# A change to a kernel

A Trainium2 kernel in Tile for eight cores. Each change is traced through the code before it is run; then its result is given, and at the end why.

## The inputs

From the reference program:

~~~python
kernel_name = 'mk_decoder_preln_d1_seqx_r8_8033e1'
~~~

The reference program's inputs, by name, type and shape, before any split over the cores:

~~~text
x: bfloat16 [8, 256, 128]
ctx_1024: bfloat16 [8, 1601, 128]
fside_BxS2_0: bfloat16 [8, 1601]
L0_attn_WQ_w: bfloat16 [128, 128]
L0_attn_WQ_b: bfloat16 [128]
L0_attn_WK_w: bfloat16 [128, 128]
L0_attn_WK_b: bfloat16 [128]
L0_attn_WV_w: bfloat16 [128, 128]
L0_attn_WV_b: bfloat16 [128]
L0_attn_Wo_w: bfloat16 [128, 128]
L0_attn_Wo_b: bfloat16 [128]
L0_xattn_wq: bfloat16 [128, 128]
L0_xattn_bq: bfloat16 [128]
L0_xattn_wk: bfloat16 [128, 128]
L0_xattn_bk: bfloat16 [128]
L0_xattn_wv: bfloat16 [128, 128]
L0_xattn_bv: bfloat16 [128]
L0_xattn_wo: bfloat16 [128, 128]
L0_xattn_bo: bfloat16 [128]
L0_ffn_gate_w: bfloat16 [8, 128]
L0_ffn_w_gate: bfloat16 [8, 128, 256]
L0_ffn_w_up: bfloat16 [8, 128, 256]
L0_ffn_w_down: bfloat16 [8, 256, 128]
~~~

## The kernel

This version passes the check below.

~~~python
import numpy as np
import ml_dtypes
from concourse import mybir, bass
BF = mybir.dt.bfloat16
F16 = mybir.dt.float16
F32 = mybir.dt.float32
ENG = mybir.EngineType
ALU = mybir.AluOpType
ACT = mybir.ActivationFunctionType
SCALE = float(1.0 / np.sqrt(8.0))
SHIFT = 24.0
NEG = -60000.0
B8 = ("core_a", "core_b", "hbm")
def input_shard_spec():
    return {
        "x": (B8, None, None),
        "ctx_1024": (B8, None, None),
        "fside_BxS2_0": (B8, None),
    }
def _tables():
    d = np.arange(128)
    j = d % 8
    perm = np.zeros((128, 128), np.float32)
    for e in range(128):
        if e % 8 < 4:
            perm[e + 4, e] = -1.0
        else:
            perm[e - 4, e] = 1.0
    eye = np.eye(128, dtype=np.float32)
    freq = 1.0 / 10000.0 ** (2.0 * np.arange(4) / 8.0)
    ang = freq[j % 4][:, None] * np.arange(256)[None, :]
    rowm = (d // 32)[:, None] == np.arange(4)[None, :]
    f32 = np.concatenate([np.cos(ang), np.sin(ang), rowm], 1).astype(np.float32)
    mask = np.where(d[:, None] > d[None, :], NEG, 0.0)
    hm = ((d // 8) % 4)[:, None, None] == np.arange(4)[None, :, None]
    hm = np.broadcast_to(hm, (128, 4, 128)).reshape(128, 512)
    hind = (d // 8)[:, None] == np.arange(16)[None, :]
    bm = d[:, None] == np.arange(16)[None, :]
    f16 = np.concatenate([eye, perm, mask, hm, hind, bm], 1).astype(np.float16)
    return f32, f16, eye.astype(ml_dtypes.bfloat16)
def kernel(tc, ins, outs):
    nc = tc.nc
    out = outs[0]
    V, S, T, G = nc.vector, nc.scalar, nc.tensor, nc.gpsimd
    t32, t16, tbf = _tables()
    d32 = nc.inline_tensor(t32, name="kt32")
    d16 = nc.inline_tensor(t16, name="kt16")
    dbf = nc.inline_tensor(tbf, name="ktbf")
    with (
        tc.sbuf_pool(name="const", bufs=1) as cp,
        tc.sbuf_pool(name="work", bufs=2) as wp,
        tc.sbuf_pool(name="pp", bufs=6) as pp,
        tc.psum_pool(name="ps", bufs=1) as ps,
    ):
        def big():
            return ps.tile([128, 1024], F32, name="big", tag="big", bufs=3)
        def small():
            return ps.tile([128, 512], F32, name="misc", tag="misc", bufs=1)
        def new_acc():
            return ps.tile([128, 512], F32, name="acc", tag="acc", bufs=1)
        ctxm = tc.manual_schedule(engines={ENG.PE, ENG.Activation, ENG.DVE, ENG.Pool, ENG.SP})
        ctxm.__enter__()
        def load(name, src, shape, eng=None, dt=BF):
            t = cp.tile(shape, dt, name=name)
            (eng or nc.sync).dma_start(out=t[:], in_=src)
            return t
        def row(n):
            return ins[n][:].rearrange("(o p) -> o p", o=1)
        def tl(name, shape, dt=F32):
            return cp.tile(shape, dt, name=name)
        tiny = tl("tiny", [128, 2])
        V.memset(tiny[:], 0.0)
        zt = tl("zt", [128, 512], F16)
        G.memset(zt[:], 0.0)
        nhalf = tl("nhalf", [128, 1])
        G.memset(nhalf[:], -0.5)
        S.activation(tiny[:, 1:2], tiny[:, 0:1], ACT.Exp)
        x_sb = tl("x_sb", [128, 2, 128], BF)
        xin = ins["x"][0].rearrange("(c p) d -> p c d", p=128)
        nc.sync.dma_start(out=x_sb[:, 0, :], in_=xin[:, 0, :])
        tb = tl("tb", [128, t16.shape[1]], F16)
        nc.sync.dma_start(out=tb[:, 0:256], in_=d16[:, 0:256])
        vecA = tl("vecA", [2, 128], BF)
        G.dma_start(out=vecA[0:1, :], in_=row("L0_attn_WQ_b"))
        G.dma_start(out=vecA[1:2, :], in_=row("L0_attn_WK_b"))
        WK = load("WK", ins["L0_attn_WK_w"][:, :], [128, 128])
        WQ = load("WQ", ins["L0_attn_WQ_w"][:, :], [128, 128])
        cs = load("cs", d32[:, :], [128, 516], dt=F32)
        nc.sync.dma_start(out=x_sb[:, 1, :], in_=xin[:, 1, :])
        nc.sync.dma_start(out=tb[:, 256:], in_=d16[:, 256:])
        WV = load("WV", ins["L0_attn_WV_w"][:, :], [128, 128])
        ctx = ins["ctx_1024"][0]
        ctxn = tl("ctxn", [128, 13, 128], BF)
        vecB = tl("vecB", [4, 128], BF)
        nc.sync.dma_start(out=ctxn[:, 0:12, :], in_=ctx[0:1536, :].rearrange("(p t) d -> p t d", t=12))
        for i, n in enumerate(["L0_attn_WV_b", "L0_xattn_bk"]):
            nc.sync.dma_start(out=vecB[i : i + 1, :], in_=row(n))
        Wo = load("Wo", ins["L0_attn_Wo_w"][:, :], [128, 128])
        IB = load("IB", dbf[:, :], [128, 128])
        wk = load("wk", ins["L0_xattn_wk"][:, :], [128, 128])
        for i, n in enumerate(["L0_xattn_bq", "L0_xattn_bv"]):
            nc.gpsimd.dma_start(out=vecB[2 + i : 3 + i, :], in_=row(n))
        ro1 = load("ro1", row("L0_attn_Wo_b"), [1, 128])
        wq = load("wq", ins["L0_xattn_wq"][:, :], [128, 128])
        wv = load("wv", ins["L0_xattn_wv"][:, :], [128, 128])
        wo = load("wo", ins["L0_xattn_wo"][:, :], [128, 128])
        ro2 = load("ro2", row("L0_xattn_bo"), [1, 128])
        nc.sync.dma_start(out=ctxn[0:65, 12, :], in_=ctx[1536:1601, :])
        gw = load("gw", ins["L0_ffn_gate_w"][:, :], [8, 128])
        wg = load("wg", ins["L0_ffn_w_gate"].rearrange("e d f -> d e f"), [128, 8, 256])
        wu = load("wu", ins["L0_ffn_w_up"].rearrange("e d f -> d e f"), [128, 8, 256])
        wd = load("wd", ins["L0_ffn_w_down"].rearrange("e (p t) d -> p e t d", t=2), [128, 8, 2, 128])
        I16, PERM, MASK = tb[:, 0:128], tb[:, 128:256], tb[:, 256:384]
        HM3 = tb[:, 384:896].rearrange("p (i q) -> p i q", i=4)
        HIND, BM = tb[:, 896:912], tb[:, 912:928]
        COS, SIN, ROWM = cs[:, 0:256], cs[:, 256:512], cs[:, 512:516]
        def warm(n, cols=512, tag=big):
            p = tag()
            for _ in range(n):
                T.matmul(out=p[:, 0:cols], lhsT=zt[:, 0:128], rhs=zt[:, 0:cols], start=True, stop=True, skip_group_check=True)
        warm(5, tag=new_acc)
        wl = tl("wl", [128, 14], BF)
        fs = ins["fside_BxS2_0"]
        G.dma_start(out=wl[:, 0:12], in_=fs[0, 0:1536].rearrange("(p t) -> p t", t=12))
        G.dma_start(out=wl[0:64, 12:13], in_=fs[0, 1536:1600].rearrange("(p o) -> p o", o=1))
        etile = tl("etile", [128, 8])
        G.memset(etile[:], float(np.e))
        vself = tl("vself", [128, 2, 16, 10], F16)
        V.memset(vself[:, :, :, 8:10], 1.0)
        nshift = tl("nshift", [128, 1])
        V.memset(nshift[:], -SHIFT)
        ones = tl("ones", [128, 128], BF)
        V.memset(ones[:], 1.0)
        KP = tl("KP", [128, 2, 128], BF)
        K13 = tl("K13", [128, 128], BF)
        VP = tl("VP", [128, 8, 2, 9], BF)
        def ln_stats(src, tag):
            mv = wp.tile([128, 2], F32, name="mv" + tag, tag="mv", bufs=3)
            st = wp.tile([128, 6], F32, name="st" + tag, tag="st")
            V.bn_stats(out=st[:], in_=src)
            V.bn_aggr(out=mv[:], in_=st[:])
            r2 = wp.tile([128, 1], F32, name="r2" + tag, tag="r2", bufs=3)
            V.tensor_scalar(out=mv[:, 1:2], in0=mv[:, 1:2], scalar1=1e-5, scalar2=None, op0=ALU.add)
            G.tensor_tensor(out=r2[:], in0=mv[:, 1:2], in1=nhalf[:], op=ALU.pow)
            return mv, r2
        def ln_apply(src, mv, r2, tag):
            xn = wp.tile([128, 128], F16, name="xn" + tag, tag="xn")
            V.tensor_scalar(out=xn[:], in0=src, scalar1=mv[:, 0:1], scalar2=r2[:], op0=ALU.subtract, op1=ALU.mult)
            return xn
        def transpose_to(dst, src, eng=None):
            p = ps.tile([128, 128], F16, name="tp", tag="misc", bufs=1)
            T.transpose(out=p[:], in_=src, identity=I16)
            if eng is S:
                S.copy(out=dst, in_=p[:])
            else:
                V.tensor_copy(out=dst, in_=p[:])
        WT = tl("WT", [128, 640], BF)
        xnT = tl("xnT", [128, 256], F16)
        bqk = tl("bqk", [128, 2], BF)
        colB = tl("colB", [128, 4])
        ln = [None, None]
        ln[0] = ln_stats(x_sb[:, 0, :], "a0")
        wt = big()
        T.matmul(out=wt[:, 0:256], lhsT=WK[:], rhs=tb[:, 0:256], start=True, stop=True)
        T.matmul(out=wt[:, 256:512], lhsT=WQ[:], rhs=tb[:, 0:256], start=True, stop=True)
        S.copy(out=WT[:, 0:512], in_=wt[:, 0:512])
        m = small()
        T.matmul(out=m[:, 0:2], lhsT=vecA[0:2, :], rhs=I16[0:2, 0:2], start=True, stop=True)
        xn = [None, None]
        xn[0] = ln_apply(x_sb[:, 0, :], *ln[0], "a0")
        V.tensor_copy(out=bqk[:], in_=m[:, 0:2])
        ln[1] = ln_stats(x_sb[:, 1, :], "a1")
        prs = [None, None]
        def qkv_T(c):
            transpose_to(xnT[:, c * 128 : (c + 1) * 128], xn[c][:])
        def qkv_bias(c):
            pr = prs[c] = big()
            for i, (mat, b) in enumerate([(I16, 1), (I16, 0), (PERM, 1), (PERM, 0)]):
                o = (i // 2) * 512 + (i % 2) * 128
                T.matmul(out=pr[:, o : o + 128], lhsT=mat, rhs=bqk[:, b : b + 1].to_broadcast([128, 128]), start=i % 2 == 0, stop=False, skip_group_check=True)
        def qkv_proj(c):
            pr = prs[c]
            cc = slice(c * 128, (c + 1) * 128)
            for i, w in enumerate([0, 2, 1, 3]):
                o = (i // 2) * 512 + (i % 2) * 128
                T.matmul(out=pr[:, o : o + 128], lhsT=WT[:, w * 128 : (w + 1) * 128], rhs=xnT[:, cc], start=False, stop=True, skip_group_check=True)
        rope = tl("rope", [128, 2, 2, 128], F16)
        Qc = [tl(f"qc{c}", [128, 4, 128], F16) for c in range(2)]
        def qkv_rope(c):
            cc = slice(c * 128, (c + 1) * 128)
            pr = prs[c]
            ta = wp.tile([128, 2, 128], F32, name="ta")
            tb2 = wp.tile([128, 2, 128], F32, name="tb2")
            cb = COS[:, cc].unsqueeze(1).to_broadcast([128, 2, 128])
            sb = SIN[:, cc].unsqueeze(1).to_broadcast([128, 2, 128])
            V.tensor_tensor(out=ta[:], in0=pr[:, 0:256].rearrange("p (i q) -> p i q", i=2), in1=cb, op=ALU.mult)
            V.tensor_tensor(out=tb2[:], in0=pr[:, 512:768].rearrange("p (i q) -> p i q", i=2), in1=sb, op=ALU.mult)
            V.tensor_tensor(out=rope[:, c], in0=ta[:], in1=tb2[:], op=ALU.add)
            V.tensor_tensor(out=Qc[c][:], in0=rope[:, c, 1, :].unsqueeze(1).to_broadcast([128, 4, 128]), in1=HM3, op=ALU.mult)
        def qkv_v(c):
            vp = small()
            T.matmul(out=vp[:, 0:128], lhsT=xnT[:, c * 128 : (c + 1) * 128], rhs=WT[:, 512:640], start=True, stop=True)
            S.copy(out=vself[:, c, :, 0:8], in_=vp[:, 0:128].rearrange("p (h j) -> p h j", h=16))
        def s_mask(sc):
            for u in range(2):
                T.matmul(out=sc[:, u * 512 : (u + 1) * 512], lhsT=I16, rhs=MASK.unsqueeze(1).to_broadcast([128, 4, 128]), start=True, stop=False)
        def s_scores(sc, c, kt, half):
            for u in range(2):
                r = slice(64 * half + 32 * u, 64 * half + 32 * u + 32)
                T.matmul(out=sc[:, u * 512 : (u + 1) * 512], lhsT=rope[r, kt, 0, :], rhs=Qc[c][r].rearrange("p i q -> p (i q)"), start=kt != c, stop=True)
        def s_exp(sc):
            P = pp.tile([128, 1024], BF, name="P", tag="P")
            S.activation(P[:], sc[:], ACT.Exp, scale=SCALE, bias=nshift[:])
            return P
        def s_av(acc, P, kt, half, first):
            for hh in range(8):
                h = half * 8 + hh
                T.matmul(out=acc[:, h * 10 : h * 10 + 10], lhsT=P[:, hh * 128 : (hh + 1) * 128], rhs=vself[:, kt, h, :], start=first and hh == 0, stop=True, skip_group_check=True)
        xb = tl("xb", [128, 2, 128])
        bo2 = tl("bo2", [128, 128])
        WoT = tl("WoT", [128, 128], BF)
        x1 = tl("x1", [128, 2, 128])
        x2 = tl("x2", [128, 2, 128])
        xb2 = tl("xb2", [128, 2, 128])
        yc = [tl(f"y{c}", [128, 128], BF) for c in range(2)]
        every = [tl(f"every{c}", [128, 8, 128], BF) for c in range(2)]
        def exchange(c):
            with tc.collective(replica_groups=[list(range(8))], shared_outs=[every[c][:]], sems=1) as cc:
                (recv,) = cc.sems
                cc.remote_dma_broadcast_einops(every[c][:], yc[c][:], remote_sem=recv, repeat="R p f -> S p R f")
                cc.wait_inc(recv, 16, acquire=[every[c][:]])
            nc.sync.dma_start(out=out[:, c * 128 : (c + 1) * 128, :].rearrange("r p f -> p r f"), in_=every[c][:])
        QX = [tl(f"qx{c}", [128, 4, 128], F16) for c in range(2)]
        QU = [tl(f"qu{c}", [128, 128], F16) for c in range(2)]
        okt = tl("okt", [128, 4, 2, 16])
        def fin(acc, w, base, wT, dst, tag, k):
            st = {}
            def f1():
                r = wp.tile([128, 16], F32, name="rc" + tag, tag="rc")
                a3 = acc[:, 0 : 16 * w].rearrange("p (h j) -> p h j", h=16)
                V.reciprocal(out=r[:], in_=a3[:, :, 8])
                at = st["at"] = wp.tile([128, 16, 8], F16, name="at" + tag, tag="at")
                V.tensor_tensor(out=at[:], in0=a3[:, :, 0:8], in1=r[:].unsqueeze(2).to_broadcast([128, 16, 8]), op=ALU.mult)
                st["r"] = r
            def f2():
                st["aT"] = wp.tile([128, 128], F16, name="aT" + tag, tag="aT")
                transpose_to(st["aT"][:], st["at"][:].rearrange("p h j -> p (h j)"))
            def f3():
                o = small()
                T.matmul(out=o[:, 0:128], lhsT=st["aT"][:], rhs=wT, start=True, stop=True)
                V.tensor_tensor(out=dst, in0=base, in1=o[:, 0:128], op=ALU.add)
            return [f1, f2, f3]
        def to_q(c):
            st = {}
            def q1():
                st["ln"] = ln_stats(x1[:, c, :], f"b{c}")
            def q2():
                st["xn"] = ln_apply(x1[:, c, :], *st["ln"], f"b{c}")
            def xb_():
                G.tensor_tensor(out=xb2[:, c, :], in0=x1[:, c, :], in1=bo2[:], op=ALU.add)
            def q3():
                st["xT"] = wp.tile([128, 128], F16, name="x1T", tag="x1T")
                transpose_to(st["xT"][:], st["xn"][:])
            def q4():
                q = small()
                T.matmul(out=q[:, 0:128], lhsT=wq[:], rhs=st["xT"][:], start=True, stop=True)
                V.tensor_scalar(out=QU[c][:], in0=q[:, 0:128], scalar1=colB[:, 2:3], scalar2=None, op0=ALU.add)
                V.tensor_tensor(out=QX[c][:], in0=QU[c][:].unsqueeze(1).to_broadcast([128, 4, 128]), in1=HM3, op=ALU.mult)
            return [q1, q2, q3, q4, xb_]
        ctxT = tl("ctxT", [128, 14, 128], BF)
        KTr = tl("KTr", [128, 14, 128], BF)
        KTM = tl("KTM", [128, 4, 1536], BF)
        VX = tl("VX", [128, 12, 16, 9], BF)
        V13 = tl("V13", [128, 16, 9], BF)
        wf = tl("wf", [128, 14])
        gwT = tl("gwT", [128, 8], BF)
        def kv(b, ev=None, tag="misc"):
            cT = ctxT[:, b * 4 : b * 4 + 4, :].rearrange("p t k -> p (t k)")
            kr = KTr[:, b * 4 : b * 4 + 4, :].rearrange("p t k -> p (t k)")
            def k1():
                p = ps.tile([128, 4, 128], BF, name="ctp", tag=tag, bufs=1)
                for t in range(4):
                    T.transpose(out=p[:, t, :], in_=ctxn[:, b * 4 + t, :], identity=IB[:])
                V.tensor_copy(out=ctxT[:, b * 4 : b * 4 + 4, :], in_=p[:])
            def k2():
                p = ps.tile([128, 512], F32, name="kvp", tag=tag, bufs=1)
                T.matmul(out=p[:], lhsT=wk[:], rhs=cT, start=True, stop=True)
                if ev is S:
                    S.activation(kr, p[:], ACT.Identity, bias=colB[:, 1:2])
                else:
                    V.tensor_scalar(out=kr, in0=p[:], scalar1=colB[:, 1:2], scalar2=None, op0=ALU.add)
            def km(g, eng):
                def f():
                    o = KTM[:, g, b * 512 : (b + 1) * 512]
                    if eng is V:
                        V.tensor_scalar(out=o, in0=kr, scalar1=ROWM[:, g : g + 1], scalar2=None, op0=ALU.mult)
                    else:
                        G.tensor_scalar(out=o, in0=kr, scalar1=ROWM[:, g : g + 1], scalar2=1.0, op0=ALU.mult, op1=ALU.mult)
                return f
            def k3():
                p = ps.tile([128, 512], F32, name="kvp", tag=tag, bufs=1)
                for t in range(4):
                    T.matmul(out=p[:, t * 128 : (t + 1) * 128], lhsT=ctxT[:, b * 4 + t, :], rhs=wv[:], start=True, stop=True, skip_group_check=True)
                V.tensor_tensor(
                    out=VX[:, b * 4 : b * 4 + 4, :, 0:8], in0=p[:].rearrange("p (t h j) -> p t h j", t=4, h=16),
                    in1=wf[:, b * 4 : b * 4 + 4].unsqueeze(2).unsqueeze(3).to_broadcast([128, 4, 16, 8]), op=ALU.mult,
                )
            return k1, k2, km, k3
        def kv_tail():
            st = {}
            def t1():
                p = ps.tile([128, 128], BF, name="ctp2", tag="misc", bufs=1)
                T.transpose(out=p[:, 0:65], in_=ctxn[0:65, 12, :], identity=IB[0:65, 0:65])
                V.tensor_copy(out=ctxT[:, 12, :].rearrange("p (s k) -> p s k", s=2), in_=p[:, 0:64].unsqueeze(1).to_broadcast([128, 2, 64]))
                V.tensor_copy(out=ctxT[:, 13, :], in_=p[:, 64:65].to_broadcast([128, 128]))
            def t2():
                p = small()
                T.matmul(out=p[:, 0:65], lhsT=wk[:], rhs=ctxT[:, 12:14, :].rearrange("p t k -> p (t k)")[:, 64:129], start=True, stop=True)
                V.tensor_scalar(out=KTr[:, 12, 0:65], in0=p[:, 0:65], scalar1=colB[:, 1:2], scalar2=None, op0=ALU.add)
                for pr_ in range(2):
                    for s_ in range(2):
                        g = pr_ + 2 * s_
                        G.tensor_copy(out=KP[32 * g : 32 * g + 32, pr_, 64 * s_ : 64 * s_ + 64], in_=KTr[32 * g : 32 * g + 32, 12, 0:64])
                V.tensor_scalar(out=K13[:, 0:16], in0=HIND, scalar1=KTr[:, 12, 64:65], scalar2=None, op0=ALU.mult)
            def t3():
                p = small()
                for t in (12, 13):
                    T.matmul(out=p[:, (t - 12) * 128 : (t - 11) * 128], lhsT=ctxT[:, t, :], rhs=wv[:], start=True, stop=True, skip_group_check=True)
                T.matmul(out=p[:, 256:264], lhsT=gw[:], rhs=I16[0:8, 0:8], start=True, stop=True, skip_group_check=True)
                p3 = p[:, 0:256].rearrange("p (t h j) -> p t h j", t=2, h=16)
                V.tensor_scalar(out=VP[0:64, :, 0, 0:8], in0=p3[0:64, 0, 0:8, :], scalar1=wf[0:64, 12:13], scalar2=None, op0=ALU.mult)
                V.tensor_scalar(out=VP[64:128, :, 1, 0:8], in0=p3[64:128, 0, 8:16, :], scalar1=wf[64:128, 12:13], scalar2=None, op0=ALU.mult)
                V.scalar_tensor_tensor(out=V13[:, :, 0:8], in0=p3[:, 1, :, :], scalar=wf[:, 13:14], in1=BM.unsqueeze(2).to_broadcast([128, 16, 8]), op0=ALU.mult, op1=ALU.mult)
                V.tensor_copy(out=gwT[:], in_=p[:, 256:264])
            return [t1, t2, t3]
        G.dma_start(out=wl[64:128, 12:13], in_=fs[0, 1536:1600].rearrange("(p o) -> p o", o=1))
        G.dma_start(out=wl[:, 13:14], in_=fs[0:1, 1600:1601].to_broadcast([128, 1]))
        G.memset(KP[:], 0.0)
        G.memset(K13[:], 0.0)
        G.memset(VP[:], 0.0)
        def rope_a(c):
            cc = slice(c * 128, (c + 1) * 128)
            ta = wp.tile([128, 2, 128], F32, name="ta")
            V.tensor_tensor(out=ta[:], in0=prs[c][:, 0:256].rearrange("p (i q) -> p i q", i=2), in1=COS[:, cc].unsqueeze(1).to_broadcast([128, 2, 128]), op=ALU.mult)
            return ta
        def rope_b(c, ta):
            cc = slice(c * 128, (c + 1) * 128)
            tb2 = wp.tile([128, 2, 128], F32, name="tb2")
            V.tensor_tensor(out=tb2[:], in0=prs[c][:, 512:768].rearrange("p (i q) -> p i q", i=2), in1=SIN[:, cc].unsqueeze(1).to_broadcast([128, 2, 128]), op=ALU.mult)
            return tb2
        def rope_c(c, ta, tb2):
            V.tensor_tensor(out=rope[:, c], in0=ta[:], in1=tb2[:], op=ALU.add)
            V.tensor_tensor(out=Qc[c][:], in0=rope[:, c, 1, :].unsqueeze(1).to_broadcast([128, 4, 128]), in1=HM3, op=ALU.mult)
        def rope_a(c):
            cc = slice(c * 128, (c + 1) * 128)
            ta = wp.tile([128, 2, 128], F32, name="ta")
            V.tensor_tensor(out=ta[:], in0=prs[c][:, 0:256].rearrange("p (i q) -> p i q", i=2), in1=COS[:, cc].unsqueeze(1).to_broadcast([128, 2, 128]), op=ALU.mult)
            return ta
        def rope_b(c):
            cc = slice(c * 128, (c + 1) * 128)
            tb2 = wp.tile([128, 2, 128], F32, name="tb2")
            V.tensor_tensor(out=tb2[:], in0=prs[c][:, 512:768].rearrange("p (i q) -> p i q", i=2), in1=SIN[:, cc].unsqueeze(1).to_broadcast([128, 2, 128]), op=ALU.mult)
            return tb2
        def rope_c(c, ta, tb2):
            V.tensor_tensor(out=rope[:, c], in0=ta[:], in1=tb2[:], op=ALU.add)
        def rope_d(c):
            V.tensor_tensor(out=Qc[c][:], in0=rope[:, c, 1, :].unsqueeze(1).to_broadcast([128, 4, 128]), in1=HM3, op=ALU.mult)
        def vproj(c, eng):
            vp = small()
            T.matmul(out=vp[:, 0:128], lhsT=xnT[:, c * 128 : (c + 1) * 128], rhs=WT[:, 512:640], start=True, stop=True)
            eng(out=vself[:, c, :, 0:8], in_=vp[:, 0:128].rearrange("p (h j) -> p h j", h=16))
        warm(8, 128, tag=new_acc)
        qkv_T(0)
        qkv_bias(0)
        qkv_proj(0)
        xn[1] = ln_apply(x_sb[:, 1, :], *ln[1], "a1")
        ta0 = rope_a(0)
        T.matmul(out=wt[:, 512:640], lhsT=WV[:], rhs=I16, start=True, stop=True, skip_group_check=True)
        S.copy(out=WT[:, 512:640], in_=wt[:, 512:640])
        sc0 = [big(), big()]
        s_mask(sc0[0])
        vproj(0, S.copy)
        s_mask(sc0[1])
        qkv_T_ps = ps.tile([128, 128], F16, name="tp", tag="misc", bufs=1)
        T.transpose(out=qkv_T_ps[:], in_=xn[1][:], identity=I16)
        tb0 = rope_b(0)
        rope_c(0, ta0, tb0)
        rope_d(0)
        V.tensor_copy(out=xnT[:, 128:256], in_=qkv_T_ps[:])
        for h in range(2):
            s_scores(sc0[h], 0, 0, h)
        P0 = [s_exp(sc0[h]) for h in range(2)]
        qkv_bias(1)
        qkv_proj(1)
        m = small()
        T.matmul(out=m[:, 0:4], lhsT=vecB[0:4, :], rhs=I16[0:4, 0:4], start=True, stop=True)
        ta1 = rope_a(1)
        tb1 = rope_b(1)
        V.tensor_copy(out=colB[:], in_=m[:, 0:4])
        bvr = tl("bvr", [128, 2, 128], BF)
        G.tensor_tensor(out=bvr[:, 0, :], in0=ones[:], in1=colB[:, 0:1].to_broadcast([128, 128]), op=ALU.mult)
        G.tensor_tensor(out=bvr[:, 1, :], in0=ones[:], in1=colB[:, 3:4].to_broadcast([128, 128]), op=ALU.mult)
        rope_c(1, ta1, tb1)
        m = small()
        T.matmul(out=m[:, 0:128], lhsT=Wo[:], rhs=I16, start=True, stop=True)
        V.tensor_copy(out=WoT[:], in_=m[:, 0:128])
        rope_d(1)
        acc = new_acc()
        s1 = [(0, 0), (0, 1), (1, 0), (1, 1)]
        sc1 = [None] * 4
        P1 = [None] * 4
        def sc_alloc(i):
            sc1[i] = big()
            if s1[i][0] == 1:
                s_mask(sc1[i])
        def sc_emit(i):
            kt, h = s1[i]
            s_scores(sc1[i], 1, kt, h)
        kb0 = kv(0, S, "acc")
        sc_alloc(0)
        sc_alloc(2)
        s_av(acc, P0[0], 0, 0, True)
        m = small()
        T.matmul(out=m[:, 0:128], lhsT=ones[0:1, :], rhs=ro1[:], start=True, stop=False)
        T.matmul(out=m[:, 0:128], lhsT=bvr[:, 0, :], rhs=WoT[:], start=False, stop=True)
        s_av(acc, P0[1], 0, 1, False)
        sc_emit(0)
        P1[0] = s_exp(sc1[0])
        f0 = fin(acc, 10, xb[:, 0, :], WoT[:], x1[:, 0, :], "s0", 0)
        f0[0]()
        V.tensor_tensor(out=xb[:], in0=x_sb[:], in1=m[:, 0:128].unsqueeze(1).to_broadcast([128, 2, 128]), op=ALU.add)
        V.tensor_scalar(out=wf[:], in0=wl[:], scalar1=1e-20, scalar2=None, op0=ALU.add)
        G.tensor_copy(out=VX[:, :, :, 8], in_=wf[:, 0:12].unsqueeze(2).to_broadcast([128, 12, 16]))
        sc_alloc(1)
        sc_emit(1)
        P1[1] = s_exp(sc1[1])
        f0[1]()
        kb0[0]()
        sc_emit(2)
        f0[2]()
        kb0[1]()
        P1[2] = s_exp(sc1[2])
        q0 = to_q(0)
        q0[0]()
        sc_alloc(3)
        sc_emit(3)
        P1[3] = s_exp(sc1[3])
        kb0[2](2, G)()
        kb0[2](3, G)()
        q0[1]()
        kb0[2](0, V)()
        q0[2]()
        kb0[2](1, V)()
        q0[3]()
        kb0[3]()
        def late_av():
            vproj(1, V.tensor_copy)
            acc = new_acc()
            for i, (kt, h) in enumerate(s1):
                s_av(acc, P1[i], kt, h, i == 0)
            late_av.f1 = fin(acc, 10, xb[:, 1, :], WoT[:], x1[:, 1, :], "s1", 1)
        def bo2_():
            m = small()
            T.matmul(out=m[:, 0:128], lhsT=ones[0:1, :], rhs=ro2[:], start=True, stop=False)
            T.matmul(out=m[:, 0:128], lhsT=bvr[:, 1, :], rhs=wo[:], start=False, stop=True)
            V.tensor_copy(out=bo2[:], in_=m[:, 0:128])
            q0[4]()
            G.tensor_copy(out=VP[0:64, :, 0, 8], in_=wf[0:64, 12:13].to_broadcast([64, 8]))
            G.tensor_copy(out=VP[64:128, :, 1, 8], in_=wf[64:128, 12:13].to_broadcast([64, 8]))
            V.tensor_scalar(out=V13[:, :, 8], in0=BM, scalar1=wf[:, 13:14], scalar2=None, op0=ALU.mult)
        accs = [None, None]
        a_first = [True, True]
        def grp_scores(c, lhs):
            q = QX[c][:].rearrange("p i q -> p (i q)")
            sc = big()
            for u in range(2):
                T.matmul(out=sc[:, u * 512 : (u + 1) * 512], lhsT=lhs[u], rhs=q, start=True, stop=True)
            return sc
        def item(c, kind, t=0, half=0):
            if kind == "g":
                lhs = [KTM[:, 2 * half + u, t * 128 : (t + 1) * 128] for u in range(2)]
            else:
                lhs = [KP[:, 0, :], KP[:, 1, :]]
            return (c, kind, t, half, lhs)
        def av(it, P):
            c, kind, t, half, _ = it
            if accs[c] is None:
                accs[c] = new_acc()
            acc = accs[c]
            if kind == "g":
                for hh in range(8):
                    h = half * 8 + hh
                    T.matmul(out=acc[:, h * 9 : h * 9 + 9], lhsT=P[:, hh * 128 : (hh + 1) * 128], rhs=VX[:, t, h, :], start=a_first[c], stop=True, skip_group_check=True)
                    a_first[c] = False
            else:
                a4 = acc[:, 0:144].rearrange("p (s h j) -> p h s j", s=2, h=8)
                for h in range(8):
                    T.matmul(out=a4[:, h, :, :], lhsT=P[:, h * 128 : (h + 1) * 128], rhs=VP[:, h, :, :], start=False, stop=True, skip_group_check=True)
        def odd(c):
            def f():
                odd.sc = small()
                T.matmul(out=odd.sc[:, 0:128], lhsT=K13[:], rhs=QU[c][:], start=True, stop=True)
            def f2():
                odd.P = wp.tile([128, 128], BF, name="P13", tag="P13")
                S.activation(odd.P[:], odd.sc[:, 0:128], ACT.Exp, scale=SCALE)
            def g():
                T.matmul(out=accs[c][:, 0:144], lhsT=odd.P[:], rhs=V13[:].rearrange("p h j -> p (h j)"), start=False, stop=True, skip_group_check=True)
            return [f, f2, g]
        def ffn_pieces(c, last):
            st = {}
            def prep1():
                st["ln"] = ln_stats(x2[:, c, :], f"c{c}")
            def prep2():
                st["xn"] = ln_apply(x2[:, c, :], *st["ln"], f"c{c}")
            def prep3():
                xT = st["xT"] = wp.tile([128, 128], F16, name="x3T", tag="x3T")
                transpose_to(xT[:], st["xn"][:])
                st["hT"] = wp.tile([128, 16, 128], BF, name="hT", tag="hT")
                st["th"] = {}
                st["gu"] = {}
            def route1():
                p = small()
                T.matmul(out=p[:, 0:8], lhsT=st["xT"][:], rhs=gwT[:], start=True, stop=True)
                lg = st["lg"] = wp.tile([128, 8], F32, name="lg", tag="lg")
                V.tensor_copy(out=lg[:], in_=p[:, 0:8])
                m8 = st["m8"] = wp.tile([128, 8], F32, name="m8", tag="m8")
                V.max(out=m8[:], in_=lg[:])
                z = wp.tile([128, 8], F32, name="z", tag="z")
                V.tensor_scalar(out=z[:], in0=lg[:], scalar1=m8[:, 0:1], scalar2=None, op0=ALU.subtract)
                st["z"] = z
                if last:
                    ex = st["ex"] = wp.tile([128, 8], F32, name="ex", tag="ex")
                    G.tensor_tensor(out=ex[:], in0=etile[:], in1=z[:], op=ALU.pow)
            def route1b():
                ex = st["ex"] = wp.tile([128, 8], F32, name="ex", tag="ex")
                S.activation(ex[:], st["z"][:], ACT.Exp)
            def route2():
                Z = wp.tile([128, 1], F32, name="Z", tag="Z")
                V.reduce_sum(out=Z[:], in_=st["ex"][:], axis=mybir.AxisListType.X)
                cw = st["cw"] = wp.tile([128, 8], F32, name="cw", tag="cw")
                sm = wp.tile([128, 1], F32, name="sm", tag="sm")
                V.scalar_tensor_tensor(out=cw[:], in0=st["lg"][:], scalar=st["m8"][:, 1:2], in1=st["ex"][:], op0=ALU.is_ge, op1=ALU.mult, accum_out=sm[:])
                V.scalar_tensor_tensor(out=sm[:], in0=Z[:], scalar=1e-20, in1=sm[:], op0=ALU.mult, op1=ALU.add)
                rs = wp.tile([128, 1], F32, name="rs", tag="rs")
                V.reciprocal(out=rs[:], in_=sm[:])
                V.tensor_scalar(out=cw[:], in0=cw[:], scalar1=rs[:], scalar2=1.0 if last else 0.5, op0=ALU.mult, op1=ALU.mult)
            def mm2(p):
                def f():
                    gu = st["gu"][p] = small()
                    for part, w in enumerate((wg, wu)):
                        for fh in range(2):
                            o = part * 256 + fh * 128
                            T.matmul(out=gu[:, o : o + 128], lhsT=w[:, p, fh::2], rhs=st["xT"][:], start=True, stop=True, skip_group_check=True)
                return f
            def act2(p):
                def f():
                    th = st["th"][p] = wp.tile([128, 256], F32, name="th2", tag="th2", bufs=2)
                    S.activation(th[:], st["gu"][p][:, 0:256], ACT.Tanh, scale=0.5)
                return f
            def mul2(p):
                def f():
                    th, gu = st["th"][p], st["gu"][p]
                    V.scalar_tensor_tensor(out=th[:], in0=th[:], scalar=1.0, in1=gu[:, 0:256], op0=ALU.add, op1=ALU.mult)
                    V.tensor_tensor(out=st["hT"][:, p * 2 : p * 2 + 2, :].rearrange("p k q -> p (k q)"), in0=th[:], in1=gu[:, 256:512], op=ALU.mult)
                return f
            def gmm(qd):
                def f():
                    if qd < 3:
                        t_ = big()
                        st["g", qd], st["u", qd] = t_[:, 0:512], t_[:, 512:1024]
                    else:
                        st["g", qd], st["u", qd] = new_acc()[:], small()[:]
                    for w, o_ in ((wg, st["g", qd]), (wu, st["u", qd])):
                        for k in range(4):
                            e, fh = (qd * 4 + k) // 2, k % 2
                            T.matmul(out=o_[:, k * 128 : (k + 1) * 128], lhsT=w[:, e, fh::2], rhs=st["xT"][:], start=True, stop=True, skip_group_check=True)
                return f
            def act(qd):
                def f():
                    th = st["th"][qd] = wp.tile([128, 512], F32, name="th", tag="th", bufs=4)
                    S.activation(th[:], st["g", qd], ACT.Silu)
                return f
            def mul(qd):
                def f():
                    V.tensor_tensor(
                        out=st["hT"][:, qd * 4 : qd * 4 + 4, :].rearrange("p k q -> p (k q)"), in0=st["th"][qd][:],
                        in1=st["u", qd], op=ALU.mult,
                    )
                return f
            def down(qd, tailq=False):
                def f():
                    yo = big() if tailq or last else small()
                    for e2 in range(2):
                        e = qd * 2 + e2
                        for fh in range(2):
                            T.matmul(out=yo[:, e2 * 128 : (e2 + 1) * 128], lhsT=st["hT"][:, e * 2 + fh, :], rhs=wd[:, e, fh, :], start=fh == 0, stop=fh == 1, skip_group_check=True)
                    st["yo", qd] = yo
                return f
            def comb(qd):
                def f():
                    yo = st["yo", qd]
                    for e2 in range(2):
                        e = qd * 2 + e2
                        cur = st.get(("c", e2), x2[:, c, :] if e2 == 0 else None)
                        dst = wp.tile([128, 128], F32, name="ya", tag=f"ya{e2}")[:]
                        if cur is None:
                            V.tensor_scalar(out=dst, in0=yo[:, e2 * 128 : (e2 + 1) * 128], scalar1=st["cw"][:, e : e + 1], scalar2=None, op0=ALU.mult)
                        else:
                            V.scalar_tensor_tensor(out=dst, in0=yo[:, e2 * 128 : (e2 + 1) * 128], scalar=st["cw"][:, e : e + 1], in1=cur, op0=ALU.mult, op1=ALU.add)
                        st["c", e2] = dst
                    if qd == 3:
                        V.tensor_tensor(out=yc[c][:], in0=st["c", 0], in1=st["c", 1], op=ALU.add)
                return f
            def scal(qd):
                def f():
                    for e2 in range(2):
                        t_ = st["sc", qd * 2 + e2] = wp.tile([128, 128], BF, name="ys", tag="ys", bufs=4)
                        S.activation(t_[:], st["yo", qd][:, e2 * 128 : (e2 + 1) * 128], ACT.Copy, scale=st["cw"][:, qd * 2 + e2 : qd * 2 + e2 + 1])
                return f
            def accu(qd):
                def f():
                    if qd == 2:
                        st["ysum"] = small()
                    for e2 in range(2):
                        T.matmul(out=st["ysum"][:, 0:128], lhsT=IB[:], rhs=st["sc", qd * 2 + e2][:], start=qd == 2 and e2 == 0, stop=qd == 3 and e2 == 1)
                return f
            def fin_y():
                t_ = wp.tile([128, 128], F32, name="yz", tag="yz")
                V.tensor_tensor(out=t_[:], in0=st["c", 0], in1=st["c", 1], op=ALU.add)
                V.tensor_tensor(out=yc[c][:], in0=t_[:], in1=st["ysum"][:, 0:128], op=ALU.add)
            return dict(prep1=prep1, prep2=prep2, prep3=prep3, route1=route1, route1b=route1b, route2=route2, mm2=mm2, act2=act2, mul2=mul2, gmm=gmm, act=act, mul=mul, down=down, comb=comb, scal=scal, accu=accu, fin_y=fin_y)
        def seq(*fs_):
            def f():
                for g in fs_:
                    g()
            return f
        items = []
        hooks = {}
        for c in range(2):
            base = len(items)
            its = [item(c, "g", t, h) for t in range(12) for h in range(2)]
            its.insert(20, item(c, "p"))
            items += its
            o = odd(c)
            at_ = base + (21, 2)[c]
            hooks.setdefault(at_, []).append(o[0])
            hooks.setdefault(at_ + 1, []).append(o[1])
            hooks.setdefault(at_ + 2, []).append(o[2])
        def hook(i, *f):
            hooks.setdefault(i, []).extend(f)
        q1 = to_q(1)
        kb1, kb2 = kv(1), kv(2)
        hook(0)
        hook(1, q1[0])
        hook(2, kb1[0], q1[1])
        hook(3, kb1[1], kb1[2](0, V), kb1[2](1, V), kb1[2](2, G), kb1[2](3, G))
        hook(4, kb1[3])
        hook(5, q1[2])
        hook(6, q1[3])
        hook(7, bo2_, q1[4])
        hook(9, kb2[0])
        hook(10, kb2[1], kb2[2](0, V), kb2[2](1, V), kb2[2](2, G), kb2[2](3, G))
        hook(11, kb2[3])
        for i, f in enumerate(kv_tail()):
            hook(13 + i, f)
        n = len(items)
        B = n // 2
        F0 = ffn_pieces(0, False)
        def x0fin():
            x0 = fin(accs[0], 9, xb2[:, 0, :], wo[:], x2[:, 0, :], "x0", 2)
            hook(B, x0[1])
            hook(B + 1, x0[2], F0["prep1"])
            hook(B + 2, F0["prep2"])
            x0[0]()
        hook(B - 1, x0fin)
        hook(B + 3, F0["prep3"])
        hook(B + 4, F0["route1"])
        hook(B + 5, F0["route1b"])
        late = []
        b = B + 5
        for qd in range(4):
            for pp_ in range(2):
                p = 2 * qd + pp_
                hook(b, F0["mm2"](p))
                hook(b + 1, F0["act2"](p), F0["mul2"](p))
                b += 2
            if qd == 0:
                hook(b, F0["route2"])
            if b < n - 1:
                hook(b, F0["down"](qd), F0["comb"](qd))
                b += 1
            else:
                late.append(qd)
        scs = {}
        scs[0] = grp_scores(0, items[0][4])
        scs[1] = grp_scores(0, items[1][4])
        late_av()
        f1 = late_av.f1
        f1[0]()
        hooks[0].insert(0, f1[1])
        hooks[1].insert(0, f1[2])
        for i in range(n):
            it = items[i]
            P = pp.tile([128, 1024], BF, name="P", tag="P")
            S.activation(P[:], scs.pop(i)[:], ACT.Exp, scale=SCALE)
            if i + 2 < n:
                scs[i + 2] = grp_scores(items[i + 2][0], items[i + 2][4])
            av(it, P)
            for f in hooks.get(i, []):
                f()
        xf = fin(accs[1], 9, xb2[:, 1, :], wo[:], x2[:, 1, :], "x1", 3)
        S.activation(tiny[:, 1:2], tiny[:, 0:1], ACT.Silu)
        F1 = ffn_pieces(1, True)
        xf[0]()
        for qd in late:
            F0["down"](qd, True)()
        xf[1]()
        warm(6, 128)
        xf[2]()
        warm(24, 128)
        F1["prep1"]()
        for qd in late:
            F0["comb"](qd)()
        F1["prep2"]()
        F1["prep3"]()
        warm(6, 128)
        exchange(0)
        gmm, act, mul, down, comb, scal, accu = (F1[k] for k in ("gmm", "act", "mul", "down", "comb", "scal", "accu"))
        gmm(0)()
        F1["route1"]()
        act(0)()
        gmm(1)()
        act(1)()
        mul(0)()
        gmm(2)()
        act(2)()
        mul(1)()
        gmm(3)()
        act(3)()
        mul(2)()
        down(0)()
        down(1)()
        F1["route2"]()
        mul(3)()
        down(2)()
        comb(0)()
        scal(2)()
        accu(2)()
        down(3)()
        comb(1)()
        scal(3)()
        accu(3)()
        F1["fin_y"]()
        exchange(1)
        ctxm.__exit__(None, None, None)
~~~

## The check

Each version is built for the chip and then run in the instruction-level simulator with its race detector on. The run must end, and the outputs must be finite and agree with the reference within bounds. A version can fail by a data race, a semaphore race, a deadlock, NaN or inf, wrong values, a read of memory that it has not written, or a refusal by the build. The simulator fills memory that was never written with NaN and refuses most reads of bytes that still belong to an earlier tile. Tile gives a tile its slot at its first write; tiles of one tag take their slots in the order in which the code first writes them, while other ready work may be reordered; a deadlock over slots is found when the kernel is built. The race detector takes semaphore waits and drains, with what follows from them, as order. Queue order serves between TensorE's matmuls and transposes, except in the row-tile case below; on another engine it does not order a compute instruction's write after an earlier compute instruction's read, whatever the distance. It also counts as data races, when nothing orders them, two engines on one PSUM bank and 32-partition quadrant, reads included; two matmuls from different row tiles of one tiling mode into one bank and quadrant; and two Pool instructions in which different Q7 cores both read or both write the same 16 partitions, the cores being counted from each operand's start partition. A wait on an engine's compute instruction covers its earlier compute instructions. Most reads of SBUF or PSUM bytes last written under another tensor's name are refused, padding included.

## Change 1, to the kernel above

~~~diff
--- before.py
+++ after.py
@@ -232,16 +232,17 @@
             nc.sync.dma_start(out=out[:, c * 128 : (c + 1) * 128, :].rearrange("r p f -> p r f"), in_=every[c][:])
         QX = [tl(f"qx{c}", [128, 4, 128], F16) for c in range(2)]
         QU = [tl(f"qu{c}", [128, 128], F16) for c in range(2)]
-        okt = tl("okt", [128, 4, 2, 16])
-        def fin(acc, w, base, wT, dst, tag, k):
-            st = {}
+        okt = tl("okt", [128, 4, 2, 16], BF)
+        def fin(acc, w, base, wT, dst, tag, k, at=None):
+            st = {"at": at}
             def f1():
                 r = wp.tile([128, 16], F32, name="rc" + tag, tag="rc")
                 a3 = acc[:, 0 : 16 * w].rearrange("p (h j) -> p h j", h=16)
                 V.reciprocal(out=r[:], in_=a3[:, :, 8])
                 at = st["at"] = wp.tile([128, 16, 8], F16, name="at" + tag, tag="at")
                 V.tensor_tensor(out=at[:], in0=a3[:, :, 0:8], in1=r[:].unsqueeze(2).to_broadcast([128, 16, 8]), op=ALU.mult)
-                st["r"] = r
+                G.tensor_scalar(out=okt[:, k, 0, :], in0=r[:], scalar1=1e-30, scalar2=1.0, op0=ALU.is_ge, op1=ALU.mult)
+                G.tensor_scalar(out=okt[:, k, 1, :], in0=r[:], scalar1=1e30, scalar2=1.0, op0=ALU.is_le, op1=ALU.mult)
             def f2():
                 st["aT"] = wp.tile([128, 128], F16, name="aT" + tag, tag="aT")
                 transpose_to(st["aT"][:], st["at"][:].rearrange("p h j -> p (h j)"))
@@ -708,19 +709,118 @@
             av(it, P)
             for f in hooks.get(i, []):
                 f()
+        def slow_path():
+            sp = {}
+            def t(name, shape, dt=F32):
+                return wp.tile(shape, dt, name=name, tag=name, bufs=1)
+            i32_ = t("zi32", [128, 128])
+            V.tensor_copy(out=i32_[:], in_=I16)
+            lw = t("zlw", [128, 14])
+            S.activation(lw[:], wf[:], ACT.Ln)
+            V.tensor_copy(out=lw[64:65, 12:13], in_=lw[64:65, 13:14])
+            p = small()
+            T.matmul(out=p[0:14, 0:128], lhsT=lw[:], rhs=i32_[:], start=True, stop=True)
+            lwT = t("zlwT", [14, 128])
+            V.tensor_scalar(out=lwT[:], in0=p[0:14, 0:128], scalar1=1.0 / SCALE, scalar2=None, op0=ALU.mult)
+            DW = t("zDW", [14, 14, 128])
+            V.tensor_tensor(out=DW[:], in0=lwT[:].unsqueeze(1).to_broadcast([14, 14, 128]), in1=i32_[0:14, 0:14].unsqueeze(2).to_broadcast([14, 14, 128]), op=ALU.mult)
+            DWf = DW[:].rearrange("p t k -> p (t k)")
+            o32 = t("zo32", [14, 128])
+            V.memset(o32[:], 1.0)
+            KTf = KTr[:].rearrange("p t k -> p (t k)")
+            def softmax(sc, n):
+                mx = t("zmx", [128, 1])
+                V.reduce_max(out=mx[:], in_=sc, axis=mybir.AxisListType.X)
+                V.tensor_scalar(out=mx[:], in0=mx[:], scalar1=-SCALE, scalar2=None, op0=ALU.mult)
+                P = t("zP", [128, 1664], F16)
+                den = t("zden", [128, 1])
+                S.activation(P[:, 0:n], sc, ACT.Exp, scale=SCALE, bias=mx[:], accum_out=den[:])
+                V.reciprocal(out=den[:], in_=den[:])
+                return P, den
+            def pT(P, j, rows):
+                pt = ps.tile([128, 128], F16, name="tp", tag="misc", bufs=1)
+                T.transpose(out=pt[0:rows, :], in_=P[:, j * 128 : j * 128 + rows], identity=I16)
+                q = wp.tile([128, 128], F16, name="zPT", tag="zPT", bufs=2)
+                V.tensor_copy(out=q[0:rows, :], in_=pt[0:rows, :])
+                return q
+            for c in range(2):
+                at = t("zat", [128, 16, 8], F16)
+                with tc.For_i(0, 16, 1) as h:
+                    qh = t("zqh", [128, 128], F16)
+                    V.tensor_tensor(out=qh[:], in0=rope[:, c, 1, :], in1=HIND[:, bass.ds(h, 1)].to_broadcast([128, 128]), op=ALU.mult)
+                    sc = big()
+                    n = 128 * (c + 1)
+                    T.matmul(out=sc[:, c * 128 : n], lhsT=MASK, rhs=I16, start=True, stop=False, skip_group_check=True)
+                    for j in range(c + 1):
+                        T.matmul(out=sc[:, j * 128 : (j + 1) * 128], lhsT=qh[:], rhs=rope[:, j, 0, :], start=False, stop=True, skip_group_check=True)
+                    P, den = softmax(sc[:, 0:n], n)
+                    o = new_acc()
+                    for j in range(c + 1):
+                        q = pT(P, j, 128)
+                        T.matmul(out=o[:, 0:8], lhsT=q[:], rhs=vself[:, j, bass.ds(h, 1), 0:8].rearrange("p o j -> p (o j)"), start=j == 0, stop=j == c)
+                    V.tensor_scalar(out=at[:, bass.ds(h, 1), :].rearrange("p o j -> p (o j)"), in0=o[:, 0:8], scalar1=den[:], scalar2=None, op0=ALU.mult)
+                for f in fin(None, 10, xb[:, c, :], WoT[:], x1[:, c, :], f"y{c}", 0, at)[1:]:
+                    f()
+                for f in to_q(c):
+                    f()
+                at = t("zat", [128, 16, 8], F16)
+                with tc.For_i(0, 16, 1) as h:
+                    qh = t("zqh", [128, 128], F16)
+                    V.tensor_tensor(out=qh[:], in0=QU[c][:], in1=HIND[:, bass.ds(h, 1)].to_broadcast([128, 128]), op=ALU.mult)
+                    sl = t("zs", [128, 1601])
+                    for j in range(4):
+                        a, b = j * 512, min(1601, j * 512 + 512)
+                        sc = small()
+                        T.matmul(out=sc[:, 0 : b - a], lhsT=qh[:], rhs=KTf[:, a:b], start=True, stop=False)
+                        T.matmul(out=sc[:, 0 : b - a], lhsT=o32[:], rhs=DWf[:, a:b], start=False, stop=True)
+                        V.tensor_copy(out=sl[:, a:b], in_=sc[:, 0 : b - a])
+                    P, den = softmax(sl[:], 1601)
+                    o = new_acc()
+                    for j in range(13):
+                        r = 128 if j < 12 else 65
+                        q = pT(P, j, r)
+                        T.matmul(out=o[:, 0:128], lhsT=q[0:r, :], rhs=ctxn[0:r, j, :], start=j == 0, stop=j == 12)
+                    g = t("zg", [128, 128], F16)
+                    V.tensor_scalar(out=g[:], in0=o[:, 0:128], scalar1=den[:], scalar2=None, op0=ALU.mult)
+                    gT = t("zgT", [128, 128], F16)
+                    transpose_to(gT[:], g[:])
+                    p = small()
+                    T.matmul(out=p[:, 0:8], lhsT=gT[:], rhs=wv[:, bass.ds(h * 8, 8)], start=True, stop=True)
+                    V.tensor_copy(out=at[:, bass.ds(h, 1), :].rearrange("p o j -> p (o j)"), in_=p[:, 0:8])
+                for f in fin(None, 9, xb2[:, c, :], wo[:], x2[:, c, :], f"z{c}", 0, at)[1:]:
+                    f()
+            F = ffn_pieces(0, True)
+            for k in ("prep1", "prep2", "prep3", "route1", "route2"):
+                F[k]()
+            for qd in range(4):
+                F["gmm"](qd)()
+                F["act"](qd)()
+                F["mul"](qd)()
+            for qd in range(4):
+                F["down"](qd)()
+                F["comb"](qd)()
         xf = fin(accs[1], 9, xb2[:, 1, :], wo[:], x2[:, 1, :], "x1", 3)
         S.activation(tiny[:, 1:2], tiny[:, 0:1], ACT.Silu)
         F1 = ffn_pieces(1, True)
         xf[0]()
         for qd in late:
             F0["down"](qd, True)()
+        pm = small()
+        T.matmul(out=pm[0:1, 0:128], lhsT=ones[:, 0:1], rhs=okt[:].rearrange("p k o h -> p (k o h)"), start=True, stop=True)
+        fl = tl("fl", [1, 2])
+        fli = tl("fli", [1, 1], mybir.dt.int32)
         xf[1]()
         warm(6, 128)
+        V.tensor_reduce(out=fl[:, 0:1], in_=pm[0:1, 0:128], axis=mybir.AxisListType.X, op=ALU.min)
+        V.tensor_scalar(out=fli[:], in0=fl[:, 0:1], scalar1=127.5, scalar2=None, op0=ALU.is_lt)
         xf[2]()
-        warm(24, 128)
-        F1["prep1"]()
         for qd in late:
             F0["comb"](qd)()
+        v = nc.values_load(fli[0:1, 0:1], engines=[ENG.PE, ENG.Activation, ENG.DVE, ENG.Pool, ENG.SP], min_val=0, max_val=1)
+        with tc.If(v != 0, preferred_fallthrough_block=False):
+            slow_path()
+        F1["prep1"]()
+        warm(12, 128)
         F1["prep2"]()
         F1["prep3"]()
         warm(6, 128)
~~~

### Trace

1. The diff, hunk by hunk.
 - `okt` becomes BF, [128, 4, 2, 16], in the `const` pool.
 - `fin` gains `at=None` and `st = {"at": at}`. Its `f1` drops `st["r"]` and adds two Pool `tensor_scalar` writes into `okt[:, k, 0/1, :]` from `r`.
 - `slow_path` is new. It uses `z...` tiles of `wp`, PSUM tags `misc`, `big` and `acc`, and `For_i` loops over 16 heads.
 - In the tail, `pm = small()` (tag `misc`, bufs=1) and its matmul come before `xf[1]()`. `fl` and `fli` are new.
 - A `tensor_reduce` of `pm` and a compare follow `xf[1]()` and `warm(6, 128)`.
 - `F0["comb"]` moves ahead of `F1["prep1"]`, `warm(24, 128)` becomes `warm(12, 128)`, and `values_load` and an `If` around `slow_path()` are added.

2. Flags in `f1`. Outside `slow_path`, `fin` is called with k = 0 ("s0"), 1 ("s1"), 2 ("x0") and 3 ("x1"), and each of these calls runs `f1`. So all four k and both middle indices are written, which is 4·2·16 = 128 columns. The operands are SBUF only, F32 in and BF out, so the Trainium skill's bar on Pool touching PSUM is not met. Does a later `rc` tile overwrite `r` while Pool reads it? `rc` has two slots, and Tile makes the next writer of a slot wait for every accessor of the previous tile, the Pool reads included. `okt` is fully written before `pm`'s matmul under its own name, and Tile tracks the Pool-to-PE dependency. This place is clean.

3. Shape of the flag matmul. `lhsT=ones[:, 0:1]` is [128, 1] BF and `rhs` is [128, 128] BF, giving `pm[0:1, 0:128]` in F32, one bank. With every flag 1 each sum is 128, and the minimum 128 is not below 127.5, so `fli` is 0 on ordinary data. The DVE read has one PSUM input. The arithmetic holds.

4. Life of `pm`'s slot. `small()` is `ps.tile([128, 512], F32, name="misc", tag="misc", bufs=1)`, so the tag has one slot. `pm` takes it at `T.matmul(out=pm[0:1, 0:128], ...)`. Its only reader is `V.tensor_reduce(out=fl[:, 0:1], in_=pm[0:1, 0:128], ...)`. The release of `pm` therefore waits for that DVE instruction.

5. What stands between write and read? `xf[1]()` does. It is `f2`, which calls `transpose_to(st["aT"][:], ...)`. That function makes `p = ps.tile([128, 128], F16, name="tp", tag="misc", bufs=1)`, then issues `T.transpose(out=p[:], ...)`, and with `eng` None it issues `V.tensor_copy(out=dst, in_=p[:])`. So the next tile of tag `misc` is first written before `pm`'s reader appears in the code.

6. Could the scheduler put the reduce earlier on DVE? The whole kernel sits inside `ctxm = tc.manual_schedule(engines={ENG.PE, ENG.Activation, ENG.DVE, ENG.Pool, ENG.SP})`, which names DVE and PE, so each of those queues keeps the written order. The relevant part of each queue:
 - PE: `pm` matmul, transpose of `xf[1]`, warm matmuls.
 - DVE: `tensor_copy` of `xf[1]`, `tensor_reduce` of `pm`, compare.

 The waits are then as follows. The transpose needs the `misc` slot, hence the completed `tensor_reduce`. The `tensor_reduce` stands behind the `tensor_copy` on DVE. The `tensor_copy` needs the transpose's output. This is a closed ring of three instructions.

7. Does the passing code contain the same shape, which would show this reading of the order to be wrong? The other held `misc` tiles answer that.
 - `m` with `ro1`: written, then `f0[0]()`, which takes no `misc`, then `V.tensor_tensor(out=xb[:], ... m ...)`, and only then `f0[1]()`.
 - `qkv_T_ps`: read by `V.tensor_copy(out=xnT[:, 128:256], ...)` before the next `small()`.
 - `odd.sc` for c=1: made at hook 27 and read at hook 28 by `o[1]`. That hook was registered before `F0["prep3"]`, so it is emitted ahead of that transpose. Hook 27 otherwise holds only `prep2`, with no `misc`.
 - `mm2` tiles: made at b, read by `act2` and `mul2` at b+1, and the next `misc` comes no earlier than b+2.
 - `gmm(3)`'s `small()`: read by `mul(3)` before `accu(2)` takes `ysum`.

 Everywhere else the last reader precedes the tag's next first write. Only the new `pm` breaks that pattern.

8. Could the slot be free in some other way? `misc` has bufs=1, and both `small()` and `transpose_to` name the same pool `ps`. The `If` comes later and does not lie in the ring. Nor can the transpose go first: tiles of one tag are first written in code order, and `pm`'s matmul precedes it on PE. The ring stands on every schedule.

9. Remaining tail. The late list: n = 50, B = 25, b starts at 30, and the quads' downs fall at b = 34, 39 and 44. Quad 3 reaches b = 49, which is not below 49, so `late` = [3]. Its `yo` is in `big`, which has three slots, and `warm` calls take the others without readers. Moving `comb` earlier shortens that hold. No second ring arises there.

10. `slow_path` indices. `KTf[:, 1536:1601]` covers `KTr[:, 12, 0:65]`, which `t2` wrote. `lw[64:65, 12:13]` takes the 1601st key's log from column 13. F32 operands pair with F32 (`lw`/`i32_`, `o32`/`DWf`), and 16-bit operands with 16-bit. `fin(None, ...)[1:]` skips `f1`, so `None` is never indexed. In `pT` the `misc` tile is copied out at once, and so is the one in the score loop. `zat` is first written inside a `For_i` and read after it; the printed lines do not show how the builder treats that. The head-indexed `bass.ds` operands on PE are likewise left to the builder. Neither is needed for the finding.

11. Weighing. A build refusal inside `slow_path` is only possible. The ring between `pm`, the transpose of `xf[1]`, its `tensor_copy` and the `tensor_reduce` is certain under the fixed DVE and PE orders. It does not depend on data or on the branch, and such a slot deadlock is found when the kernel is built. The forecast is a deadlock over the single `misc` slot.

Verdict before the run: it deadlocks (chance of passing: 4 in 100).

### Result

The version deadlocked.

~~~text
concourse.bass_interp.DeadlockException: Deadlock detected!
Tile tp_1369 (needed by I-1370, InstMatmult from kernel.py::152) is waiting for a slot of tag 'misc' of pool 'ps' (bufs=1); all of that tag's slots are held by misc_1364.
If the tiles on a line above must be live at the same time, raise bufs= for their tag or give some of them another tag.
Core 0, ins I-1371, InstTensorCopy from kernel.py::156 deadlocked waiting for instruction I-1370, InstMatmult from kernel.py::152 to complete in instruction I-1371
Core 0, ins I-1373, InstMatmult from kernel.py::120 deadlocked waiting for instruction I-1370, InstMatmult from kernel.py::152 to start in instruction I-1373
Core 0, ins I-1374, InstMatmult from kernel.py::120 deadlocked waiting for instruction I-1373, InstMatmult from kernel.py::120 to start in instruction I-1374
Core 0, ins I-1375, InstMatmult from kernel.py::120 deadlocked waiting for instruction I-1374, InstMatmult from kernel.py::120 to start in instruction I-1375
Core 0, ins I-1379, InstTensorReduce from kernel.py::814 deadlocked waiting for instruction I-1371, InstTensorCopy from kernel.py::156 to start in instruction I-1379
Core 0, ins I-1380, InstTensorScalarPtr from kernel.py::815 deadlocked waiting for instruction I-1379, InstTensorReduce from kernel.py::814 to complete in instruction I-1380
Core 0, ins I-1382, InstMatmult from kernel.py::251 deadlocked waiting for instruction I-1371, Ins
~~~

## Trying a fix

Steps 4 to 6 found this fault: `misc_1364` is `pm`, `tp_1369` is the tile of the transpose I-1370, and I-1371 and I-1379 are the copy and the reduce. The repair must put `pm`'s only reader before `xf[1]()`, which leaves the PSUM banks unchanged.

~~~diff
--- before.py
+++ after.py
@@ -810,8 +810,8 @@
         fl = tl("fl", [1, 2])
         fli = tl("fli", [1, 1], mybir.dt.int32)
+        V.tensor_reduce(out=fl[:, 0:1], in_=pm[0:1, 0:128], axis=mybir.AxisListType.X, op=ALU.min)
+        V.tensor_scalar(out=fli[:], in0=fl[:, 0:1], scalar1=127.5, scalar2=None, op0=ALU.is_lt)
         xf[1]()
         warm(6, 128)
-        V.tensor_reduce(out=fl[:, 0:1], in_=pm[0:1, 0:128], axis=mybir.AxisListType.X, op=ALU.min)
-        V.tensor_scalar(out=fli[:], in0=fl[:, 0:1], scalar1=127.5, scalar2=None, op0=ALU.is_lt)
         xf[2]()
         for qd in late:
~~~

The reduce now waits only for the flag matmul and the DVE work before it, so `pm` leaves the single `misc` slot before the transpose asks for it. No tile or bank is added. On ordinary data every flag is 1 and the branch is skipped. What the deadlock may have hidden is a fault in the loops of `slow_path` or at the join of the `If`; the printed slot uses there show no second ring. Chance of passing: 77 in 100.

The patched version passed the check.

The run confirms that with `pm`'s reduce ahead of `xf[1]()` the version builds and passes; the patched version was not run on a chip. The patch cures the ring and keeps the whole change. The transpose and copy of `xf[1]` now wait for the flag reduce. Moving the reader was not the only repair, as the "must" above suggests: issuing the flag matmul after `xf[1]()`, just before the reduce, would also break the ring and would leave the banks unchanged. The run does not show whether `slow_path` was taken.

## Why change 1 failed

The deciding rule, from the code's order and the message: under a fixed queue order, a one-slot tile's last reader must not stand behind an instruction that waits, directly or through others, for the tag's next tile to be written. Before the change, each `misc` tile with a reader had its last reader written ahead of the tag's next first write, so emission order itself kept the slot moving.

On a chip. The build stops while the instructions are being ordered, so no program exists and nothing reaches a chip.

The trace in hindsight. The forecast was right. Steps 4 to 6 decided it and hold: one `misc` slot, a reader behind `xf[1]()`, and fixed DVE and PE order. Recounted: 4·2·16 = 128 flags; n = 50, B = 25, downs at 34, 39 and 44, b = 49 for the last quad, so `late` = [3]. Step 10 left two doubts to the builder, `zat` written inside a `For_i` and head-indexed operands; the patched version keeps `slow_path` unchanged, so its build accepts both. Whether the branch ever ran, and its values, no run shows.

To carry over. When a new tile is added to a one-slot tag under a manual schedule, list every first write of that tag between the tile's write and its last reader, including those hidden in helpers such as `transpose_to`, and check that the reader does not queue behind one of them or behind an instruction that waits for one.
